# A change to a kernel

A Trainium2 kernel in raw Bass. Each change is traced through the code before it is run; then its result is given, and at the end why.

## The inputs

The reference program's inputs, by name, type and shape:

~~~text
x: float32 [8, 192, 48, 48]
L0_conv_in_proj_w: float32 [768, 192]
L0_conv_conv_w: float32 [384, 1, 3, 3]
L0_conv_conv_b: float32 [384]
L0_conv_x_proj_w: float32 [4, 44, 384]
L0_conv_dt_w: float32 [4, 384, 12]
L0_conv_dt_b: float32 [4, 384]
L0_conv_A_logs: float32 [1536, 16]
L0_conv_Ds: float32 [1536]
L0_conv_ln_w: float32 [384]
L0_conv_ln_b: float32 [384]
L0_conv_out_proj_w: float32 [192, 384]
L1_conv_w_qkv: float32 [576, 192]
L1_conv_b_qkv: float32 [576]
L1_conv_w_dw: float32 [576, 1, 3, 3]
L1_conv_b_dw: float32 [576]
L1_conv_w_proj: float32 [192, 192]
L1_conv_b_proj: float32 [192]
L1_conv_temperature: float32 [4, 1, 1]
~~~

## The kernel

This version passes the check below. Parts that the changes do not touch are left out, as marked.

~~~python
from contextlib import ExitStack
import numpy as np
import concourse.bass as bass
from concourse import mybir
F32 = mybir.dt.float32
BF16 = mybir.dt.bfloat16
ALU = mybir.AluOpType
ACT = mybir.ActivationFunctionType
ds = bass.ds
NB, C, H, W = 8, 192, 48, 48
L = H * W
CP = 96
CT = C // CP
DI = 384
J = DI // 128
K, N, R = 4, 16, 12
CH = 8 * W
NC = L // CH
HP = H + 2
PAD = HP * HP
# ... lines 21 to 45 left out
NP, ND, NT = len(POOL_N), len(DVE_N), 3 * len(TURN_N)
# ... lines 47 to 76 left out
UK = 3
UC = UK * NC
UNIT_AT = (10, 14)
# ... lines 80 to 82 left out
def build(nc, t, out):
    ctx = ExitStack()
    with ctx:
        def sb(name, shape, dt=F32):
            return ctx.enter_context(nc.sbuf_tensor(name, shape, dt))
        def sem(name):
            return ctx.enter_context(nc.semaphore(name))
# ... lines 90 to 122 left out
        xn_d = nc.dram_tensor("x_normed", (NB + 2, CP, CT, L), F32, kind="Internal").ap()
        z_d = nc.dram_tensor("z_raw", (NB + 1, J, 128, L), F32, kind="Internal").ap()
        xi_d = nc.dram_tensor("x_padded", (NB + 1, J, 128, PAD), F32, kind="Internal").ap()
        xz = sb("xz", [CP, CT, CH])
        x_st = sb("x_st", [128, 10, HP])
        z_st = sb("z_st", [128, CH])
        hst = sb("hst", [128, N, J])
        gst = sb("gst", [CP, CT, 6, 6])
        gmv = sb("gmv", [CP, CT, 2])
        gdm = sb("gdm", [CP, CT])
        gd2 = sb("gd2", [CP, CT])
        gq = sb("gq", [CP, CT])
        gmean = sb("gmean", [CP, CT])
        glog = sb("glog", [CP, CT])
        grs = sb("grs", [CP, 2, CT])
        gnb = sb("gnb", [CP, 2, CT])
        area = sb("area", [128, AREA])
        ps = ctx.enter_context(nc.psum_tensor("ps", [128, 8, 512], F32))
        def ar(off, n, p0=0, p1=128):
            return area[p0:p1, off:off + n]
        u_v = ar(U, 2 * J * L).rearrange("p (o j l) -> p o j l", o=2, j=J)
        dts = ar(DTS, L)
        row_b = ar(ROWB, 2 * ROWS * CH).rearrange("p (s r l) -> p s r l", s=2, r=ROWS)
        row_c = ar(ROWC, 2 * ROWS * CH).rearrange("p (s r l) -> p s r l", s=2, r=ROWS)
        stage = ar(STG, 2 * L, 0, 4 * N).rearrange("p (o l) -> p o l", o=2)
        y_v = ar(Y, J * L).rearrange("p (j l) -> p j l", j=J)
        dlt = ar(DEL, 2 * JC).rearrange("p (b j l) -> p b j l", b=2, j=J)
        du = ar(DU, 2 * JC).rearrange("p (b j l) -> p b j l", b=2, j=J)
        dbu = ar(DBU, NH * JC).rearrange("p (b j l) -> p b j l", b=NH, j=J)
        hb = ar(HB, NH * JC).rearrange("p (b j l) -> p b j l", b=NH, j=J)
        ht = ar(HT, JC).rearrange("p (t c) -> p t c", t=3)
        c_t = ar(CT_T, 2 * MT * 32).rearrange("p (t n) -> p t n", n=32)
        xpad_l = [ar(i, PAD) for i in (XPAD, XPAD2)]
        xpads = [v.rearrange("p (h w) -> p h w", h=HP) for v in xpad_l]
        w_qkv = ar(WQ, CT * QT * 128, 0, CP).rearrange("p (t m) -> p t m", t=CT)
        w_pr = ar(WPR, PAIRS * C).rearrange("p (i c) -> p i c", i=PAIRS)
        z_first = ar(XS, J * L).rearrange("p (j l) -> p j l", j=J)
        xf = ar(XF, CT * L, 0, CP).rearrange("p (t l) -> p t l", t=CT)
        x_v = ar(X, CT * L, 0, CP).rearrange("p (t l) -> p t l", t=CT)
        xn1 = ar(XN1, CT * L, 0, CP).rearrange("p (t l) -> p t l", t=CT)
        z_v = ar(Z, J * L).rearrange("p (j l) -> p j l", j=J)
        sq_v = ar(SQ, J * L).rearrange("p (j l) -> p j l", j=J)
        q_v = ar(Q, PAIRS * L).rearrange("p (i l) -> p i l", i=PAIRS)
        kz = ar(KZ, PAIRS * L).rearrange("p (i l) -> p i l", i=PAIRS)
        v_v = ar(V, PAIRS * L).rearrange("p (i l) -> p i l", i=PAIRS)
        vt = ar(VT, PAIRS * MT * 128).rearrange("p (i m c) -> p i m c", i=PAIRS, m=MT)
        xp2 = [ar(XP2 + i * PADS, PAD).rearrange("p (h w) -> p h w", h=HP) for i in range(3)]
        kr = ar(KS, 2 * MT)
        kn = ar(KS + 2 * MT, PAIRS * 2 * MT).rearrange("p (i m) -> p i m", i=PAIRS)
        ksc = ar(KS + 6 * MT, PAIRS * 2 * MT).rearrange("p (i m) -> p i m", i=PAIRS)
        pb = ar(PB, 4 * QC).rearrange("p (b l) -> p b l", b=4)
        sqq = [ar(VT + L, L), ar(XP2, L)]
        sqk = [ar(V, L), ar(XP2 + L, L)]
        sum_rows = ar(SUMS, 128)
        consts = sem("consts")
        prepared = sem("prepared")
        exp_a = sem("exp_a")
        phase = sem("phase")
        passed = sem("passed")
        x_in = sem("x_in")
        stored = sem("stored")
        gn_v = sem("gn_v")
        gn_p = sem("gn_p")
        gn_a = sem("gn_a")
        w_at = sem("w_at")
        xn_out = sem("xn_out")
        xz_in = sem("xz_in")
        unit_mm = sem("unit_mm")
        unit_ev = sem("unit_ev")
        xi_out = sem("xi_out")
        xi_in = [sem("xi_in0"), sem("xi_in1")]
        z_out = sem("z_out")
        z_in = sem("z_in")
        in_mm = sem("in_mm")
        in_ev = sem("in_ev")
        pad0 = sem("pad0")
        conv = sem("conv")
        gel = sem("gel")
        uwh = sem("uwh")
        xp_mm = sem("xp_mm")
        xp_ev = sem("xp_ev")
        xp_dv = sem("xp_dv")
        rows_out = [sem("rows_out0"), sem("rows_out1")]
        b_in = [sem("b_in0"), sem("b_in1")]
        c_in = [sem("c_in0"), sem("c_in1")]
        c_ps = sem("c_ps")
        da = sem("da")
        scan = sem("scan")
        dbus = sem("dbus")
        carry = sem("carry")
        hcs = sem("hcs")
        hcp = sem("hcp")
        ysum = sem("ysum")
        ct_mm = sem("ct_mm")
        ct_cp = sem("ct_cp")
        turn_mm = sem("turn_mm")
        turn_cp = sem("turn_cp")
        turn_sum = sem("turn_sum")
        yev = sem("yev")
        dp_mm = sem("dp_mm")
        dp_rd = sem("dp_rd")
        dp_a = sem("dp_a")
        dp_v = sem("dp_v")
        dp_u = sem("dp_u")
        z_mm = sem("z_mm")
        z_ge = sem("z_ge")
        mu_mm = sem("mu_mm")
        cen = sem("cen")
        sqs = sem("sqs")
        var_mm = sem("var_mm")
        rsd = sem("rsd")
        nrm = sem("nrm")
        gate = sem("gate")
        o_mm = sem("o_mm")
        x1s = sem("x1s")
        qk_mm = sem("qk_mm")
        qk_ev = sem("qk_ev")
        cv2 = sem("cv2")
        kclr = sem("kclr")
        qsq = sem("qsq")
        n_mm = sem("n_mm")
        n_ac = sem("n_ac")
        k_v = sem("k_v")
        k_ac = sem("k_ac")
        qn = sem("qn")
        vt_mm = sem("vt_mm")
        vt_ev = sem("vt_ev")
        s_mm = sem("s_mm")
        ex = sem("ex")
        pv = sem("pv")
        o_ev = sem("o_ev")
        r_mm = sem("r_mm")
        r_ac = sem("r_ac")
        sums_in = sem("sums_in")
        on = sem("on")
        p_mm = sem("p_mm")
        x2s = sem("x2s")
        loads = [
            (w_in[:], t["w_in"]), (w_xp[:], t["w_xp"]), (w_dt[:], t["w_dt"]),
            (ident[:], t["ident"]), (a_neg[:], t["a_logs"]), (d_skip[:], t["ds"]), (w_cv[:], t["w_cv"]),
# ... lines 263 to 281 left out
        def snap(e, v):
            return v if isinstance(v, int) else e.snap(v)
        def conv_taps(e, base, i, done, src, dst, w, bias):
            base = snap(e, base + 18 * i)
            acc = dst.rearrange("p (h w) -> p h w", h=H)
# ... lines 287 to 295 left out
                        e.scalar_tensor_tensor(out=a, in0=x, scalar=w[:, i, tap:tap + 1], in1=a,
                                               op0=ALU.mult, op1=ALU.add).then_inc(done, 1)
        def conv_qkv(e, b, i):
            p, kind = divmod(i, 3)
            e.wait_ge(qk_ev, b * 36 + (6 * i + 6 + 2))
            conv_taps(e, b * 108, i, cv2, xp2[i % 3], (v_v[:, p], q_v[:, p], kz[:, p])[kind], w_dw, b_dw)
        def copy_vt(e, b, p, g):
            n = (min(4 * g + 4, MT) - 4 * g) * 128
            e.wait_ge(vt_mm, b * 10 + (5 * p + g + 1))
            e.activation(vt[:, p, 4 * g:min(4 * g + 4, MT)],
                         ps[:, 3 + g % 2, 0:n].rearrange("p (m c) -> p m c", c=128), ACT.Copy).then_inc(vt_ev, 1)
        def column_copy(e, b, j):
            wait_conv(e, b, J - 1)
            e.wait_ge(gel, b * 3 + (j + 1))
            return u_v[:, 1, j].rearrange("p (w h) -> p w h", w=W), u_v[:, 0, j].rearrange("p (h w) -> p w h", h=H)
        def walk(e, body):
            for k in range(K):
                last, nxt = ((k - 1, NC - 1) if k else None), ((k + 1, 0) if k < K - 1 else None)
                body(k, 0, 0, last, (k, 1))
                with e.Fori(0, 2) as cc:
                    c = e.snap(2 * cc)
                    body(k, c + 1, 1, (k, c), (k, c + 2))
                    body(k, c + 2, 0, (k, c + 1), (k, c + 3))
                body(k, NC - 1, 1, (k, NC - 2), nxt)
        def pos(k, c):
            return c * CH if k < 2 else (NC - 1) * CH - c * CH
        def rev(ap, k):
            return ap if k < 2 else ap[:, ::-1]
        def turn_at(m):
            for t, n in enumerate(TURN_N):
                if n + 1 <= m <= n + 3:
                    return n, 3 * t + m - n - 1, m - n - 1
            return None
        def ct_group(q):
            return q // 3, 8 * (q % 3), (8, 8, 2)[q % 3], (0, 1, 4, 5, 6, 7)[q]
        def y_chunk(k, c):
            if k % 2 == 0:
                return y_v[:, :, ds(pos(k, c), CH)]
            return y_v.rearrange("p j (h w) -> p j w h", h=H)[:, :, ds(c * 8 if k < 2 else (NC - 1) * 8 - c * 8, 8), :]
        def y_psum(k):
            p = ps[:, 5:8, 0:CH]
            return p if k % 2 == 0 else p.rearrange("p j (w h) -> p j w h", w=8)
        @block.sync
        def _(e):
            for dst, src in loads:
                e.dma_start(dst, src).then_inc(consts, 16)
            e.dma_start(xf, t["x"][0:1].rearrange("o (t p) l -> p (o t) l", p=CP)).then_inc(x_in, 16)
            def row_group(g, k, c, q, first, dst, landed):
                alone(e)
                e.dma_start(dst[:, q % 2], rows[k % 2:k % 2 + 1, 2 * N * (k // 2) + first + ROWS * q:
                                               2 * N * (k // 2) + first + ROWS * (q + 1), ds(pos(k, c), CH)]
                            .broadcast_to([128, ROWS, CH])).then_inc(landed[q % 2], 16)
            def b_group(g, k, c, q):
                e.wait_ge(dbus, g * 16 + (ROWS * q + ROWS))
                row_group(g, k, c, q, 0, row_b, b_in)
            def c_group(g, k, c, q):
                before = ROWS * ((q + 2) % 4) + ROWS
                e.wait_ge(hcp, g * NP + (NP * (q // 2) + sum(n < before for n in POOL_N)))
                alone(e)
                e.wait_ge(c_ps, g * ND + (ND * (q // 2) + sum(n < before for n in DVE_N)))
                row_group(g, k, c, q, N, row_c, c_in)
            def store_x(b, k, c):
                dst = xi_d[ds(b + 1, 1), k:k + 1].rearrange("o j p l -> p (o j l)")
                e.wait_ge(unit_ev, b * 2 * UC + c * 2 + (2 * NC * k + 1))
                alone(e)
                if isinstance(c, int):
                    r = 0 if c == 0 else 41
                    e.dma_start(dst[:, r * HP:(r + 9) * HP], x_st[:, r > 0:(r > 0) + 9].rearrange("p h w -> p (h w)"))\
                        .then_inc(xi_out, 16)
                else:
                    e.dma_start(dst[:, ds(c * 8 * HP + HP, 8 * HP)], x_st[:, 1:9].rearrange("p h w -> p (h w)"))\
                        .then_inc(xi_out, 16)
            def store_z(b, k, c):
                e.wait_ge(unit_ev, b * 2 * UC + c * 2 + (2 * NC * k + 2))
                alone(e)
                e.dma_start(z_d[ds(b + 1, 1), k:k + 1].rearrange("o j p l -> p (o j l)")[:, ds(c * CH, CH)], z_st[:])\
                    .then_inc(z_out, 16)
            def load_x(b, k, c):
                e.wait_ge(unit_mm, b * 2 * UC + c * 2 + (2 * NC * k + 2))
                alone(e)
                e.dma_start(xz[:], xn_d[ds(b + 1, 1)].rearrange("o p t l -> p (o t) l")[:, :, ds(c * CH, CH)])\
                    .then_inc(xz_in, 16)
            def scan_rows(b):
                e.wait_ge(xn_out, b * 16 + 16)
                alone(e)
                e.wait_ge(xp_dv, b * 12 + 3)
                alone(e)
                e.dma_start(rows[0][:, 0:CH], stage[:, 0, 0:CH]).then_inc(rows_out[0], 16)
                e.wait_ge(rows_out[0], b * 32 + 16)
                alone(e)
                b_group(e.snap(b * 24), 0, 0, 0)
                e.wait_ge(xp_dv, b * 12 + 8)
                alone(e)
                e.dma_start(rows[0][:, CH:L], stage[:, 0, CH:L]).then_inc(rows_out[0], 16)
# ... lines 390 to 399 stand in the diff
                            e.wait_ge(z_out, b * 16 * UC + 16)
                            alone(e)
                            e.dma_start(z_v, z_d[ds(b, 1)].rearrange("o j p l -> p (o j) l")).then_inc(z_in, 16)
                        if q < 3:
                            b_group(g, k, c, q + 1)
                        elif nxt:
                            if not last:
                                e.wait_ge(rows_out[0], b * 32 + 32)
                                alone(e)
                            if nxt[0] != k and nxt[0] == 1:
                                e.wait_ge(rows_out[1], b * 16 + 16)
# ... lines 411 to 418 stand in the diff
                            e.dma_start(rows[1], stage[:, 1]).then_inc(rows_out[1], 16)
                walk(e, body)
            def image(b, nxt):
                scan_rows(b)
                e.wait_ge(phase, b * 8 + 4)
                e.dma_start(x_v, t["x"][ds(b, 1)].rearrange("o (t p) l -> p (o t) l", p=CP)).then_inc(x_in, 16)
                e.dma_start(w_qkv, t["w_qkv"]).then_inc(w_at, 16)
                e.dma_start(w_pr, t["w_pr"]).then_inc(w_at, 16)
                wait_cv2(e, b, QT - 1)
                e.dma_start(xf, t["x"][ds(nxt, 1)].rearrange("o (t p) l -> p (o t) l", p=CP)).then_inc(x_in, 16)
                e.wait_ge(gn_v, b * 2 * GN_OPS + 4 * GN_OPS)
                alone(e)
                e.dma_start(xn_d[ds(b + 2, 1)].rearrange("o p t l -> p (o t) l"), xf).then_inc(xn_out, 16)
                e.wait_ge(xi_out, b * 16 * UC + 16 * UC + 16)
                alone(e)
                e.wait_ge(n_mm, b * 14 + 14)
                alone(e)
                for j in range(J):
                    if j == 2:
                        e.wait_ge(conv, b * 54 + (54 + 18))
                        alone(e)
                    e.dma_start(xpad_l[j % 2], xi_d[ds(b + 1, 1), j:j + 1].rearrange("o j p l -> p (o j l)"))\
                        .then_inc(xi_in[j % 2], 16)
                e.wait_ge(x2s, b * 12 + 16)
                e.dma_start(out[ds(b, 1)].rearrange("o (t p) l -> p (o t) l", p=CP), x_v).then_inc(stored, 16)
            e.wait_ge(z_ge, 6 + 18)
            e.dma_start(z_d[0:1].rearrange("o j p l -> p (o j) l"), z_first).then_inc(z_out, 16)
            e.dma_start(xf, t["x"][1:2].rearrange("o (t p) l -> p (o t) l", p=CP)).then_inc(x_in, 16)
            e.wait_ge(gn_v, 2 * GN_OPS)
            e.dma_start(xn_d[1:2].rearrange("o p t l -> p (o t) l"), xf).then_inc(xn_out, 16)
            with e.Fori(0, NB - 2) as b:
                image(b, b + 2)
                alone(e)
            for b in range(NB - 2, NB):
                image(b, NB - 1)
                alone(e)
            e.wait_ge(stored, (NB + 1) * 16)
        @block.tensor
        def _(e):
            e.wait_ge(consts, 16 * len(loads))
            e.wait_ge(prepared, 13)
            def group_sum(n, step):
                e.wait_ge(gn_v, n * GN_OPS + (14 + 4 * step))
                e.matmul(ps[0:CP, 5, 8 * step:8 * step + CT], gmat[:], (gq[:], gmv[:, :, 0])[step == 0],
                         start=True, stop=True).then_inc(gn_p, 1)
            group_sum(0, 0)
            group_sum(0, 1)
            e.wait_ge(gn_v, GN_OPS)
            for j in range(J):
                if j:
                    e.wait_ge(in_ev, 3 * j)
                for q in range(3):
                    for s in range(2):
                        for k in range(CT):
                            m = e.matmul(ps[:, 2 * q + s, 0:CH], w_in[:, k, j * 128:(j + 1) * 128],
                                         xf[:, k, (2 * q + s) * CH:(2 * q + s + 1) * CH], start=k == 0, stop=k == CT - 1)
                    m.then_inc(in_mm, 1)
            e.wait_ge(in_ev, 9)
            for j in range(J):
                for c in range(NC):
                    e.wait_ge(z_ge, 6 * j + c + 1)
                    for k in range(CT):
                        m = e.matmul(ps[:, c, 0:CH], w_in[:, k, DI + j * 128:DI + (j + 1) * 128],
                                     xf[:, k, c * CH:(c + 1) * CH], start=k == 0, stop=k == CT - 1)
                    m.then_inc(z_mm, 1)
            e.wait_ge(z_ge, 24)
            group_sum(1, 0)
            group_sum(1, 1)
            e.wait_ge(gn_v, 2 * GN_OPS)
            def front(b):
                def x_proj(o, c):
                    if c == 0:
                        e.wait_ge(gel if o == 0 else uwh, b * 3 + 3)
                    if o == 0 or c >= 2:
                        e.wait_ge(xp_ev, b * 12 + (6 * o + c + 1))
                        e.wait_ge(xp_dv, b * 12 + (6 * o + c + 1))
                    for j in range(J):
                        m = e.matmul(ps[:, 2 * o + c % 2, 0:CH], w_xp[:, j, o], u_v[:, o, j, c * CH:(c + 1) * CH],
                                     start=j == 0, stop=j == J - 1)
                    m.then_inc(xp_mm, 1)
                def turn_c(o):
                    e.wait_ge(xp_ev, b * 12 + (6 * o + 8))
                    e.wait_ge(xp_dv, b * 12 + (6 * o + 8))
                    if o == 1:
                        e.wait_ge(dp_v, b * 72 + 3)
                    alone(e)
                    for q in range(3 * o, 3 * o + 3):
                        _, t0, n, bank = ct_group(q)
                        for i in range(n):
                            t = t0 + i
# ... lines 509 to 516 left out
                        for j in range(J):
                            e.matmul(ps[:, 5 + j, 0:CH], w_dt[64:128, 0, j * 128:(j + 1) * 128], dts[64:128, 0:CH],
                                     start=True, stop=True).then_inc(dp_mm, 1)
                for c in range(NC):
                    x_proj(1, c)
                    if c == 1:
                        turn_c(0)
                turn_c(1)
            def scan_phase(b):
                def delta_tile(k, c, j, bank=0):
                    e.matmul(ps[:, bank, 0:CH], w_dt[:, k, j * 128:(j + 1) * 128], dts[:, ds(pos(k, c), CH)],
                             start=True, stop=True).then_inc(dp_mm, 1)
                e.wait_ge(ct_cp, b * GM + GM)
                def turn(g, m):
                    n, at, tt = turn_at(m)
                    if tt == 0:
                        e.wait_ge(scan, g * 48 + (3 + 3 * n + 3))
                    e.wait_ge(turn_cp, g * NT + (NT + at))
                    for j in range(J):
                        i = e.matmul(ps[:, 0, j * 128:(j + 1) * 128], hb[:, n % NH, j, tt * 128:(tt + 1) * 128],
                                     ident[:], is_transpose=True)
                    i.then_inc(turn_mm, 1)
                def turned_sum(g, m):
                    n, at, tt = turn_at(m)
                    e.wait_ge(turn_cp, g * NT + (NT + at + 1))
                    for j in range(J):
                        i = e.matmul(ps[:, 5 + j, tt * 128:(tt + 1) * 128], ht[:, tt, j * 128:(j + 1) * 128], ident[:],
                                     start=False, stop=False)
                    i.then_inc(turn_sum, 1)
                def state_sum(g, i):
                    if i in POOL_N:
                        e.wait_ge(hcp, g * NP + (NP + POOL_N.index(i) + 1))
                    else:
                        e.wait_ge(hcs, g * ND + (1 + DVE_N.index(i) + 1))
                    for j in range(J):
                        if i == 0:
                            e.wait_ge(yev, g * 3 + (j + 1))
                        m = e.matmul(ps[:, 5 + j, 0:CH], ident[:], hb[:, i % NH, j], start=i == 0, stop=i == N - 1)
                    m.then_inc(ysum, 1)
                def slot(g, m):
                    for i in SUM_ORDER:
                        if SUM_AT[i] == m and i in POOL_N:
                            state_sum(g, i)
                    if turn_at(m):
                        turn(g, m)
                    if turn_at(m - 1):
                        turned_sum(g, m - 1)
                    for i in SUM_ORDER:
                        if SUM_AT[i] == m and i in DVE_N:
                            state_sum(g, i)
                def unit(k, h, gd, i):
                    e.wait_ge(hcs, gd + (1 + DVE_N.index((8, 12)[i]) + 1))
                    e.wait_ge(xz_in, h * 16 + 16)
                    for t in range(CT):
                        at = i * DI + k * 128
                        m = e.matmul(ps[:, 1, 0:CH], w_in[:, t, at:at + 128], xz[:, t], start=t == 0, stop=t == CT - 1)
                    m.then_inc(unit_mm, 1)
                def body(k, c, par, last, nxt):
                    g = e.snap(b * 24 + (c + k * NC))
                    gd = e.snap(g * ND)
                    h = e.snap(b * UC + (c + k * NC)) if k < UK else None
                    for m in range(N):
                        j = DELTA_AT.get(m) if nxt else None
# ... lines 580 to 590 stand in the diff
                                e.matmul(ps[:, 5 + j, 0:CH], d_diag[:, j], u_v[:, 0, j, ds(pos(k, c), CH)],
                                         start=False, stop=False)
                            else:
                                e.matmul(y_psum(k)[:, j], ident[:], y_chunk(k, c)[:, j], start=False, stop=False)
                walk(e, body)
                g = e.snap(b * 24 + 23)
                slot(g, N)
                slot(g, N + 1)
            def back(b):
                alone(e)
                with e.Fori(0, 3) as cc:
                    for s in range(2):
                        e.wait_ge(cen, b * 6 + cc * 2 + (s + 1))
                        for j in range(J):
                            m = e.matmul(ps[:, 6 + s, 0:CH], mean_m[:], y_v[:, j, ds(cc * 2 * CH + s * CH, CH)],
                                         start=j == 0, stop=j == J - 1)
                        m.then_inc(mu_mm, 1)
                def variance(c):
                    e.wait_ge(sqs, b * 6 + (c + 1))
                    e.wait_ge(nrm, b * 18 + (3 * c + 3))
                    for j in range(J):
                        m = e.matmul(ps[:, c % 2, 0:CH], mean_m[:], sq_v[:, j, c * CH:(c + 1) * CH],
                                     start=j == 0, stop=j == J - 1)
                    m.then_inc(var_mm, 1)
                def out_proj(c):
                    e.wait_ge(gate, b * 18 + (3 * c + 3))
                    for h in range(CT):
                        e.wait_ge(x1s, b * 12 + (2 * c + h + 1))
                        for j in range(J):
                            m = e.matmul(ps[0:CP, 2 + 2 * (c % 2) + h, 0:CH], w_out[:, j, h * CP:(h + 1) * CP],
                                         y_v[:, j, c * CH:(c + 1) * CH], start=j == 0, stop=j == J - 1)
                        m.then_inc(o_mm, 1)
                for c in range(NC):
                    variance(c)
                    if c >= 2:
                        out_proj(c - 2)
                out_proj(NC - 2)
                out_proj(NC - 1)
            def attention(b):
                group_sum(b * 2 + 2, 0)
                group_sum(b * 2 + 2, 1)
                e.wait_ge(gn_v, b * 2 * GN_OPS + 3 * GN_OPS)
                e.wait_ge(w_at, b * 32 + 32)
                alone(e)
                def qkv(i):
                    with e.Fori(0, 3) as cc:
                        for s in range(2):
                            e.wait_ge(qk_ev, b * 36 + cc * 2 + (6 * i + s + 1))
                            for k in range(CT):
                                m = e.matmul(ps[:, 6 + s, 0:CH], w_qkv[:, k, i * 128:(i + 1) * 128],
                                             xn1[:, k, ds(cc * 2 * CH + s * CH, CH)], start=k == 0, stop=k == CT - 1)
                            m.then_inc(qk_mm, 1)
                def transpose_v(p, g):
                    if g >= 2:
                        e.wait_ge(vt_ev, b * 10 + (5 * p + g - 1))
                    for m in range(4 * g, min(4 * g + 4, MT)):
                        i = e.matmul(ps[:, 3 + g % 2, (m % 4) * 128:(m % 4) * 128 + 128],
                                     v_v[:, p, m * 128:(m + 1) * 128], ident[:], is_transpose=True)
                    i.then_inc(vt_mm, 1)
                def q_norm(p, c):
                    if c == 0:
                        e.wait_ge(qsq, b * 4 + 2 * p + 1)
                    if c >= 2:
# ... lines 654 to 746 left out
            with e.Fori(0, NB) as b:
# ... lines 748 to 754 left out
        def _(e):
# ... lines 756 to 772 left out
            for s, v in ((xp_dv, 2), (scan, 3), (hcs, 1), (yev, 3), (cen, 2), (x1s, 4), (x2s, 4), (nrm, 6), (stored, 16), (unit_mm, 2), (xi_out, 16),
# ... lines 774 to 801 left out
            def conv_tiles(b, first=False):
                for j in range(J):
                    if first:
                        e.wait_ge(pad0, 3)
# ... lines 806 to 853 left out
            def scan_phase(b):
                def body(k, c, par, last, nxt):
                    g = e.snap(b * 24 + (c + k * NC))
                    g16, g48, gd = e.snap(g * 16), e.snap(g * 48), e.snap(g * ND)
                    for i in range(N):
# ... lines 859 to 861 left out
                        if free in TURN_N:
                            e.wait_ge(turn_mm, g * NT + ((NT, 0)[before] + 3 * TURN_N.index(free) + 3))
                        else:
                            e.wait_ge(ysum, g * NS + ((NS, 0)[before] + SUM_ORDER.index(free) + 1))
# ... lines 866 to 870 left out
                        if i == 0 and last:
# ... lines 872 to 876 left out
                def times_c(g, i):
                    if i not in DVE_N:
                        return
                    d = DVE_N.index(i)
# ... lines 881 to 883 left out
                    e.tensor_tensor(hb[:, i % NH], hb[:, i % NH], ps[:, 1:2, 0:CH].broadcast_to([128, J, CH]),
# ... lines 885 to 887 left out
            def back(b):
                alone(e)
                with e.Fori(0, 3) as cc:
                    for s in range(2):
                        o = y_v[:, :, ds(cc * 2 * CH + s * CH, CH)]
                        e.wait_ge(mu_mm, b * 6 + cc * 2 + (s + 1))
                        e.tensor_tensor(o, o, ps[:, 6 + s:7 + s, 0:CH].broadcast_to([128, J, CH]),
# ... lines 895 to 981 left out
            with e.Fori(0, NB) as b:
# ... lines 983 to 989 left out
        def _(e):
# ... lines 991 to 1017 left out
            def softplus(g, par, k, op, j, bank=1, h=None):
# ... lines 1019 to 1028 left out
                else:
# ... lines 1030 to 1032 left out
                    if bank == 1 and j == 2:
                        e.wait_ge(hcs, g * ND + (1 + DVE_N.index(8) + 1 - ND))
# ... lines 1035 to 1046 left out
                    e.activation(u_v[:, 0, j], u_v[:, 0, j], ACT.Gelu).then_inc(gel, 1)
                e.preload_act_table_set("natural_log_exp_and_others")
                g0 = e.snap(b * 24)
                e.wait_ge(z_out, b * 16 * UC + 16)
                e.wait_ge(xn_out, b * 16 + 16)
                dt_rows(0, 0)
                dt_rows(0, 1)
                for j in range(J):
                    softplus(g0, 0, 0, "x", j, 5 + j)
                for n, (_, op, j) in enumerate(SOFT):
                    if n % 2 == 0 and n < 8:
                        dt_rows(0, 2 + n // 2)
                    softplus(g0, 0, 0, op, j, 5 + j)
                for c in range(NC):
                    dt_rows(1, c)
            def scan_phase(b):
                def hold_state(k, c, i):
                    src = zeros[:] if isinstance(c, int) and c == NC - 1 else hb[:, i % NH, :, CH - 1 if k < 2 else 0]
                    e.activation(hst[:, i], src, ACT.Copy).then_inc(carry, 1)
                def c_copy(g, i, nxt, h=None):
                    if i not in DVE_N:
                        return
                    if nxt and i == 2:
                        e.wait_ge(dp_rd, g * 3 + (3 + 1))
                    if h is not None and i == 14:
                        e.wait_ge(unit_ev, h * 2 + 2)
                    if nxt and i in (5, 8, 11):
                        e.wait_ge(dp_v, g * 3 + (3 + (i - 2) // 3))
                    d = DVE_N.index(i)
                    q = i // ROWS
                    e.wait_ge(c_in[q % 2], g * 32 + (16 * (q // 2) + 16))
                    e.wait_ge(hcs, g * ND + (d + 1))
                    e.activation(ps[:, 1, 0:CH], row_c[:, q % 2, i % ROWS], ACT.Copy).then_inc(c_ps, 1)
                def turned_product(g, k, c, m):
                    n, at, tt = turn_at(m)
                    t = c * 3 if k < 2 else (NC - 1) * 3 - c * 3
                    e.wait_ge(turn_mm, g * NT + (NT + at + 1))
                    e.wait_ge(turn_sum, g * NT + (NT + at - 2))
                    e.activation(ht[:, tt], ps[:, 0, 0:CH], ACT.Copy,
                                 scale=c_t[:, ds(t + (k % 2 * MT + tt), 1), k // 2 * N + n]).then_inc(turn_cp, 1)
                def unit_out(h, i):
                    e.wait_ge(unit_mm, h * 2 + (2 + i + 1))
                    e.wait_ge(xi_out if i == 0 else z_out, h * 16 + 16)
                    if i == 0:
                        e.activation(x_st[:, 1:9, 1:1 + W], ps[:, 1, 0:CH].rearrange("p (h w) -> p h w", w=W),
                                     ACT.Copy).then_inc(unit_ev, 1)
                    else:
                        e.activation(z_st[:], ps[:, 1, 0:CH], ACT.Copy).then_inc(unit_ev, 1)
                def store_y(g, k, c, j):
                    e.wait_ge(ysum, g * NS + 2 * NS)
                    e.wait_ge(turn_sum, g * NT + 2 * NT)
                    e.activation(y_chunk(k, c)[:, j], y_psum(k)[:, j], ACT.Copy).then_inc(yev, 1)
                e.wait_ge(xp_dv, b * 12 + 14)
                e.wait_ge(ct_cp, b * GM + GM)
                def body(k, c, par, last, nxt):
                    g = e.snap(b * 24 + (c + k * NC))
                    g16, g48 = e.snap(g * 16), e.snap(g * 48)
                    h = e.snap(b * UC + (c + k * NC)) if k < UK else None
                    e.wait_ge(dp_v, g * 3 + 3)
                    for i in range(N):
                        if nxt and i == 3:
                            e.wait_ge(dbus, g16 + 8)
                        for j in range(J):
# ... lines 1110 to 1117 stand in the diff
                                store_y(g - 1, *last, j + 1)
                            if j == 1 and i < 2 and last:
                                turned_product(g - 1, *last, N - 1 + i)
                            elif j == 1 and turn_at(i - 1):
                                turned_product(g, k, c, i - 1)
                        if i == 0 and last:
                            hold_state(*last, N - 1)
# ... lines 1125 to 1130 stand in the diff
                            c_copy(g, i - 1, nxt, h)
                        if i == 2 and last:
                            if k == 0:
                                e.wait_ge(rows_out[0], b * 32 + 32)
                                e.wait_ge(rows_out[1], b * 16 + 16)
                            store_y(g - 1, *last, 0)
                        if nxt:
                            for at, op, j in SOFT:
                                if at == i and op != "ln":
                                    softplus(g + 1, 1 - par, nxt[0], op, j)
                walk(e, body)
                e.wait_ge(scan, b * 1152 + (1152 + 3))
                hold_state(K - 1, NC - 1, N - 1)
                g = e.snap(b * 24 + 23)
                c_copy(g, N - 1, None)
                turned_product(g, K - 1, NC - 1, N - 1)
                turned_product(g, K - 1, NC - 1, N)
                for j in range(J):
                    store_y(g, K - 1, NC - 1, j)
            def back(b):
                alone(e)
                e.preload_act_table_set("gelu_and_others")
                e.wait_ge(z_in, b * 16 + 16)
                for j in range(J):
                    e.activation(z_v[:, j], z_v[:, j], ACT.Gelu).then_inc(z_ge, 1)
                e.preload_act_table_set("natural_log_exp_and_others")
                with e.Fori(0, 3) as cc:
                    for s in range(2):
                        e.wait_ge(cen, b * 6 + cc * 2 + (s + 3))
                        e.activation(sq_v[:, :, ds(cc * 2 * CH + s * CH, CH)], y_v[:, :, ds(cc * 2 * CH + s * CH, CH)],
                                     ACT.Square).then_inc(sqs, 1)
                with e.Fori(0, 3) as cc:
                    for s in range(2):
                        e.wait_ge(var_mm, b * 6 + cc * 2 + (s + 1))
                        e.activation(ps[:, s, 0:CH], ps[:, s, 0:CH], ACT.Ln, bias=eps5[:]).then_inc(rsd, 1)
                        e.wait_ge(rsd, b * 12 + cc * 4 + (2 * s + 1))
                        e.activation(ps[:, s, 0:CH], ps[:, s, 0:CH], ACT.Exp, scale=-0.5).then_inc(rsd, 1)
            def attention(b):
                group_std(b * 2 + 2, 1)
                def pad_qkv(i):
                    if i >= 3:
                        wait_cv2(e, b, i - 3)
                    alone(e)
                    with e.Fori(0, 3) as cc:
                        for s in range(2):
                            e.wait_ge(qk_mm, b * 36 + cc * 2 + (6 * i + s + 1))
                            e.activation(xp2[i % 3][:, ds(cc * 16 + (8 * s + 1), 8), 1:1 + W],
                                         ps[:, 6 + s, 0:CH].rearrange("p (h w) -> p h w", w=W),
                                         ACT.Identity, bias=b_qkv[:, i:i + 1]).then_inc(qk_ev, 1)
                def root(x, y, z, w, done, n):
                    e.activation(y, x, ACT.Relu, bias=ntiny[:]).then_inc(done, 1)
                    e.wait_ge(done, n + 1)
                    e.activation(z, y, ACT.Ln, scale=65536.0, bias=stiny[:]).then_inc(done, 1)
                    e.wait_ge(done, n + 2)
                    e.activation(w, z, ACT.Exp, scale=-0.5, bias=ln_shift[:]).then_inc(done, 1)
                def q_norm(p, c):
                    e.wait_ge(n_mm, b * 14 + (7 * p + c + 1))
                    s = ps[:, c % 2, 0:CH]
                    root(s, s, s, sqq[p][:, c * CH:(c + 1) * CH], n_ac,
                         b * 36 + (18 * p + 3 * c))
                def invert_sums(p, c):
                    s = ps[:, 6 - 4 * p + c % 2, 0:CH]
# ... lines 1193 to 1200 left out
                for p in range(PAIRS):
# ... lines 1202 to 1230 left out
                    with e.Fori(0, 3) as c:
# ... lines 1232 to 1241 left out
                        e.activation(q_v[:, p, ds(c * QC, QC)].rearrange("p (s l) -> p s l", s=2),
# ... lines 1243 to 1245 left out
            with e.Fori(0, NB) as b:
# ... lines 1247 to 1253 left out
        def _(e):
# ... lines 1255 to 1258 left out
            def clear_border(v):
                e.memset(v[..., 0:1, :], 0.0)
                e.memset(v[..., HP - 1:HP, :], 0.0)
                e.memset(v[..., 1:HP - 1, 0:1], 0.0)
                return e.memset(v[..., 1:HP - 1, HP - 1:HP], 0.0)
            for v in xpads:
                clear_border(v).then_inc(pad0, 1)
            e.memset(x_st[:], 0.0).then_inc(pad0, 1)
            def front(b):
# ... lines 1268 to 1270 left out
                e.tensor_tensor(o, u, ones[:, 0:1, None].broadcast_to([128, W, H]), ALU.mult).then_inc(uwh, 1)
            def scan_phase(b):
                def delta_u(g, par, k, c):
                    e.wait_ge(dp_v, g * 3 + 3)
                    e.tensor_tensor(du[:, par], dlt[:, par], u_v[:, k % 2, :, ds(pos(k, c), CH)], ALU.mult)\
# ... lines 1276 to 1279 left out
                def delta_u_b(g, i, par):
                    q = i // ROWS
                    e.wait_ge(b_in[q % 2], g * 32 + (16 * (q // 2) + 16))
                    e.tensor_tensor(dbu[:, i % NH], du[:, par],
                                    row_b[:, q % 2, i % ROWS:i % ROWS + 1].broadcast_to([128, J, CH]),
                                    ALU.mult).then_inc(dbus, 1)
                def times_c(g, i):
# ... lines 1287 to 1290 left out
                    e.tensor_tensor(hb[:, i % NH], hb[:, i % NH],
                                    row_c[:, q % 2, i % ROWS:i % ROWS + 1].broadcast_to([128, J, CH]),
# ... lines 1293 to 1295 left out
                def body(k, c, par, last, nxt):
# ... lines 1297 to 1313 left out
            def attention(b):
# ... lines 1315 to 1318 left out
                e.tensor_tensor(sum_rows.rearrange("p (h c) -> p h c", h=2), ssel[:, :, None].broadcast_to([128, 2, 64]),
                                ones[:, 0:1, None].broadcast_to([128, 2, 64]), ALU.mult).then_inc(sums_in, 1)
            with e.Fori(0, NB) as b:
# ... lines 1322 to 1328 left out
def layouts(i):
# ... lines 1330 to 1363 left out
    return {
        "x": i["x"].reshape(NB, C, L),
# ... lines 1366 to 1369 left out
        "ds": np.transpose(i["L0_conv_Ds"].reshape(K, J, 128), (2, 1, 0)),
# ... lines 1371 to 1379 left out
        "t_all": np.broadcast_to(temp, (128, HEADS)), "hones": hones, "hind": hind, "ssel": ssel,
        "sel": np.tile(np.eye(2 * N, dtype=f), (3, 1)),
    }
def kernel(**inputs):
# ... lines 1384 to 1391 left out
    out = nc.dram_tensor("out", (NB, C, L), F32, kind="ExternalOutput").ap()
    build(nc, t, out)
    r = _run(nc, [arrays], core_ids=[0])
    return r.results[0]["out"].reshape(NB, C, H, W)
~~~

## The check

Each version is built for the chip and then run in the instruction-level simulator with its race detector on. The run must end, and the outputs must be finite and agree with the reference within bounds. A version can fail by a data race, a semaphore race, a deadlock, NaN or inf, wrong values, a read of memory that it has not written, or a refusal by the build. The simulator fills memory that was never written with NaN and refuses most reads of bytes that still belong to an earlier tile.

## Change 1, to the kernel above

~~~diff
--- before.py
+++ after.py
@@ -390,10 +390,11 @@
                 def body(k, c, par, last, nxt):
                     g = e.snap(b * 24 + (c + k * NC))
                     for q in range(4):
-                        if q == 0 and last and last[0] < UK:
+                        if q == 1 and last and last[0] < UK:
+                            store_x(b, *last)
                             store_z(b, *last)
-                        if q == 3 and k < UK:
-                            store_x(b, k, c)
+                        if q == 1 and k < UK:
+                            load_x(b, k, c)
                         if q == 1 and k == UK and last[0] < UK:
                             e.wait_ge(dp_u, b * 24 + UC)
                             alone(e)
@@ -411,8 +412,6 @@
                                 alone(e)
                             b_group(g + 1, *nxt, 0)
                         c_group(g, k, c, q)
-                        if q == 0 and k < UK:
-                            load_x(b, k, c)
                         if q == 0 and not last:
                             e.wait_ge(xp_dv, b * 12 + 14)
                             alone(e)
@@ -580,11 +579,11 @@
                         if j is not None:
                             e.wait_ge(hcs, gd + (1, 2, 3)[j])
                             delta_tile(*nxt, j, 1)
+                        if k < UK and m in UNIT_AT:
+                            unit(k, h, gd, UNIT_AT.index(m))
                         if m < 2 and last:
                             slot(g - 1, N + m)
                         slot(g, m)
-                        if k < UK and m in UNIT_AT:
-                            unit(k, h, gd, UNIT_AT.index(m))
                         if m in ADD_AT:
                             j = ADD_AT[m]
                             if k == 0:
@@ -1110,8 +1109,6 @@
                             e.wait_ge(scan, g48 + (3 * i + j + 1))
                             e.activation(ps[:, 2 + j, 0:CH], dlt[:, par, j], ACT.Exp,
                                          scale=a_neg[:, j, k, i:i + 1]).then_inc(da, 1)
-                            if k < UK and j == 0 and i - 1 in UNIT_AT:
-                                unit_out(h, UNIT_AT.index(i - 1))
                             if nxt and j == 0 and i in X_AT:
                                 softplus(g + 1, 1 - par, nxt[0], "x", X_AT[i])
                             if j < 2 and i == 3 and last:
@@ -1125,6 +1122,8 @@
                             c_copy(g - 1, N - 1, None)
                         if i >= 1:
                             hold_state(k, c, i - 1)
+                        if k < UK and i - 1 in UNIT_AT:
+                            unit_out(h, UNIT_AT.index(i - 1))
                         if nxt and i in LN_AT:
                             softplus(g + 1, 1 - par, nxt[0], "ln", LN_AT[i], h=h if i == 11 else None)
                         if i >= 1:
~~~

### Trace

1. Hunks in order.
 - Sync, q tests: `store_z(b, *last)` moves from q 0 to q 1. `store_x` moves from q 3 with `(k, c)` to q 1 with `*last`. `load_x` moves to q 1. Touched: `x_st`, `z_st`, `xz`, `xi_d`, `z_d`, `xn_d`, `unit_ev`, `unit_mm`, `xi_out`, `z_out`, `xz_in`.
 - Sync, second hunk: the old `load_x` at q 0 goes.
 - Tensor: `unit` (bank 1, `unit_mm`) now precedes `slot`.
 - Scalar: `unit_out` leaves the j loop.
 - Scalar: it returns after `hold_state(k, c, i - 1)`.

2. `load_x` at q 1. It waits `unit_mm` for 2h+2. The initial value is 2, so h=0 passes at 2, h=1 needs 4 (both units of h=0) and h=17 needs 36. The old contents of `xz` have therefore been read. The unit waits `xz_in, h * 16 + 16`, one load per h, so it cannot read early. Closed by those two waits.

3. Can sync stall at q 1? In chunk h it waits `unit_ev` for 2(h-1)+1 and then 2(h-1)+2. The second comes from `unit_out(h-1, 1)` at i=15 of the previous chunk. That needs PE's unit at m=14 of that chunk, hence hcs of state 12 there, whose c rows (q 3) sync had already requested. Nothing in that chain needs a DMA behind the new wait. In the other direction, `unit_out(h, 0)` at i=11 waits `xi_out` for 16h+16: 16 initial plus h stores. Store h-1 is issued at q 1 of chunk h, whose earlier wait is `dbus` g*16+4. No cycle shows here.

4. Counts. Stores run for h=0..17: chunk (0,0) has `last` None, and chunk (3,0) stores (2,5). That gives 18 x stores and 18 z stores per image, so `xi_out` at the end reaches b*288+288+16, as the tail wait asks. The k==UK z load reads `z_d[ds(b, 1)]`, while stores go to b+1. The counts hold.

5. What does `store_x` write when given `*last`? Its branch is `isinstance(c, int)`. NC = 2304/384 = 6, HP = 50. In `walk`, body 0 gets an int. The loop bodies get `c = e.snap(2*cc)` and sums of it. The last body gets int 5, with `last = (k, NC - 2)`, int 4. Formerly the argument was the body's own c: int 0, runtime 1..4, int 5. Now it is:
 - body 1, first trip: `last = (k, c)`, runtime value 0, so the else branch;
 - body 2: runtime 1; body 3: runtime 2; body 4: runtime 3, all else branch;
 - body 5: int 4, so the int branch;
 - next k's body 0: `(k - 1, NC - 1)`, int 5.

6. Rows written in `xi_d` for one k. Runtime 0 writes offset HP, 8*HP elements: rows 1..8, without the top border row 0 that the int-0 branch `x_st[:, 0:9]` used to supply. Runtime 1, 2, 3 write rows 9..16, 17..24 and 25..32. Int 4 takes `r = 0 if c == 0 else 41` and puts chunk 4's data in rows 41..49. Int 5 then writes rows 41..49 with its own data, ordered after it because `unit_out` for h waits on `xi_out`. Row 0 and rows 33..40 get no write at all.

7. Does another line fill them? `xi_d` is an Internal DRAM tensor, and the printed writes to it are only those in `store_x`. The border memset clears `xpads` and `x_st` in SBUF, not `xi_d`. At the end of `image`, `e.dma_start(xpad_l[j % 2], xi_d[ds(b+1, 1), j:j+1]...)` reads all 2500 elements per partition, overwriting the cleared SBUF border as well. In image 0 this reads 9 unwritten rows for j=0, 1, 2, and the convolution of image 1 would take NaN from them. The whole-count waits on `xi_out` pass, so nothing stops before this read.

8. Z by comparison: `ds(c * CH, CH)` has no int branch, so runtime 0 and int 4 address rightly. `z_st` reuse is guarded by `z_out` h*16+16.

9. Bank 1 after the reordering. `unit` still waits hcs of states 8 and 12, so the DVE read of bank 1 is over. `unit_out` at i=11 and 15 still precedes `c_copy(g, i - 1)` and the ln softplus given h. Moving behind `hold_state(k, c, i - 1)` changes only ACT order, and in the PE body `delta_tile` still stands before `unit`. `X_AT`, `SUM_AT`, `NH` and parts of the softplus are left out, so whether `slot(10)` is ever needed for hcs of state 8 cannot be settled; no printed line shows a cycle.

10. Weighing: the scheduling moves appear ordered by their semaphores. The certain fault on every schedule is the changed kind of index reaching `store_x`. Image 0's tail load should meet never-written DRAM rows 0 and 33..40. Forecast: a read of unwritten memory, with NaN as its second face should the copy itself be let through.

Verdict before the run: it reads memory that it has not written, or goes out of bounds (chance of passing: 3 in 100).

### Result

The version produced NaN or inf.

~~~text
NonfiniteError: x_padded has 57600 nan elements, 18%
~~~

## Trying a fix

Steps 5 to 7 found it: 57600 is 128 partitions times 450, row 0 plus rows 33..40 at HP = 50, 18% of one 128 x 2500 slice of `x_padded`. Int 4 needs the ordinary address; row 0, constant zero, is stored once because runtime chunks 0 and 2 share one instruction.

~~~diff
--- before.py
+++ after.py
@@ -197,4 +197,5 @@
         in_ev = sem("in_ev")
         pad0 = sem("pad0")
+        top_out = sem("top_out")
         conv = sem("conv")
         gel = sem("gel")
@@ -359,6 +360,6 @@
                 e.wait_ge(unit_ev, b * 2 * UC + c * 2 + (2 * NC * k + 1))
                 alone(e)
-                if isinstance(c, int):
-                    r = 0 if c == 0 else 41
+                if isinstance(c, int) and c == NC - 1:
+                    r = 41
                     e.dma_start(dst[:, r * HP:(r + 9) * HP], x_st[:, r > 0:(r > 0) + 9].rearrange("p h w -> p (h w)"))\
                         .then_inc(xi_out, 16)
@@ -446,4 +447,9 @@
             e.wait_ge(gn_v, 2 * GN_OPS)
             e.dma_start(xn_d[1:2].rearrange("o p t l -> p (o t) l"), xf).then_inc(xn_out, 16)
+            e.wait_ge(pad0, 3)
+            e.dma_start(xi_d[1:NB + 1, :, :, 0:HP].rearrange("o j p l -> p (o j) l"),
+                        x_st[:, 0:1].broadcast_to([128, NB * J, HP])).then_inc(top_out, 16)
+            e.wait_ge(top_out, 16)
+            alone(e)
             with e.Fori(0, NB - 2) as b:
                 image(b, b + 2)
~~~

Chunks 0 to 4 now fill rows 1..40, chunk 5 fills 41..49, and the first DMA fills row 0 of every slice read. `xi_out` still counts one DMA per chunk. The new wait on `pad0` needs only the Pool memsets, which the first convolution needs anyway. The remaining risks are a refusal of the broadcast source or a race hidden behind the NaN in later images; both look small. Chance of passing: 85 in 100.

The patched version passed the check.

The run confirms that the missing rows now hold their proper values, and no second fault showed behind them. It does not test the three hunks apart, and the patched version was not run on a chip. The patch cures the fault and keeps the moved stores and loads. It orders more than it must in one place: sync waits for `top_out` before image 0, though the wait could stand before the `xpad_l` loads. That `pad0` needs "only the Pool memsets" rests partly on left-out Pool lines.

## Why change 1 failed

When the chunk index of a deferred store changes from int to runtime value or back, the writes together must still cover every row that is read, each with its own chunk's data. This follows from the code and the stated NaN fill. Before the change the body's own c protected `store_x`: int 0, runtime 1..4, int 5. By the code a chip would be harmed too: rows 33..40 would lose chunk 4's data, and row 0 would not be a sure zero border (not run).

The trace in hindsight. The forecast had the real cause. It ranked the unwritten read first, and the run reported its NaN face, which step 10 named second. Steps 5 and 6 decided it.

Step 3 is false in "whose earlier wait is `dbus` g*16+4". At q 0 sync calls `b_group(g, k, c, q + 1)`, and with four groups over N = 16 that waits for g*16+8; `c_group` then waits on `hcp` and `c_ps`, which the step does not name.

The image 1 convolution of step 7 was not reached in the failing run. Step 9 rested on left-out lines. It named no fault, and the patched version keeps that PE and ACT order, so its doubt is settled for the simulator.

To carry over. When a deferred store is handed the previous chunk's index, list for each call whether that index is a Python int or a runtime value, and add up the destination rows written by every branch that tests its type.
